# A change to a kernel

A Trainium2 kernel in Tile. Each change is traced through the code before it is run; then its result is given, and at the end why.

## The kernel

This version passes the check below. Parts that the changes do not touch are left out, as marked.

~~~python
from contextlib import ExitStack
import concourse.bass as bass
import concourse.tile as tile
from concourse import mybir
from concourse.bass import ds
from concourse.masks import make_identity, make_upper_triangular
from concourse._compat import with_exitstack
F32 = mybir.dt.float32
I32 = mybir.dt.int32
U32 = mybir.dt.uint32
AF = mybir.ActivationFunctionType
ALU = mybir.AluOpType
AX = mybir.AxisListType
P = 128
NE = 32
# ... lines 16 to 22 stand in the diff
    tc: tile.TileContext,
    x: bass.AP,
    cx: bass.AP,
    Wq: bass.AP,
    bq: bass.AP,
    Wk: bass.AP,
    bk: bass.AP,
    Wv: bass.AP,
    bv: bass.AP,
    Wo: bass.AP,
    bo: bass.AP,
    gamma: bass.AP,
    beta: bass.AP,
    Wg: bass.AP,
    W1: bass.AP,
    W2: bass.AP,
    W3: bass.AP,
    Ws1: bass.AP,
    Ws2: bass.AP,
    Ws3: bass.AP,
    out: bass.AP,
):
    nc = tc.nc
    T, D = x.shape
    B, SK, _ = cx.shape
    HD = Wq.shape[1]
    NH, DH = 16, 64
    NM = HD // P
    KC = D // P
    TB = 512
    NB = T // TB
    NC = TB // P
    HS = Ws1.shape[1]
# ... lines 56 to 69 stand in the diff
    make_identity(nc, ident)
    tri = const.tile([P, P], F32, name="tri")
    make_upper_triangular(nc, tri, diag=False)
    ones = const.tile([P, P], F32, name="ones")
    nc.gpsimd.memset(ones, 1.0)
    tri_in = const.tile([NE, NE], F32, name="tri_in")
    make_upper_triangular(nc, tri_in, diag=True)
    neg_half = const.tile([P, NC], F32, name="neg_half")
    nc.gpsimd.memset(neg_half, -0.5)
    iota_e = const.tile([P, NE], F32, name="iota_e")
# ... lines 80 to 102 stand in the diff
    wg = late.tile([P, KC, NE], F32, name="wg")
    ws13 = late.tile([P, KC, 2, HS], F32, name="ws13")
    ws2 = late.tile([P, HS // P, D], F32, name="ws2")
    bq_s = aw.tile([P, NM], F32, name="bq_s")
    wq = aw.tile([P, KC, HD], F32, name="wq")
    wo = aw.tile([P, NM, D], F32, name="wo")
    kt = aw.tile([P, B, NM, 2 * SK], F32, name="kt")
    nc.gpsimd.memset(kt, 0.0)
    v = aw.tile([SK, B, HD], F32, name="v")
    def load(blk):
        xt = late.tile([P, NC, D], F32, tag="xt", name=f"xt_{blk}", bufs=2)
        nc.sync.dma_start(xt, x[blk * TB : (blk + 1) * TB, :].rearrange("(c p) d -> p c d", p=P))
        return xt
    with tc.tile_pool(name="prep", bufs=1) as prep:
        c_sb = prep.tile([SK, B, D], F32, name="c_sb")
        nc.sync.dma_start(c_sb, cx.rearrange("b s d -> s b d"))
        wk = prep.tile([P, KC, HD], F32, name="wk")
        nc.scalar.dma_start(wk, Wk.rearrange("(k p) f -> p k f", p=P))
        bk_s = prep.tile([P, NM], F32, name="bk_s")
        nc.scalar.dma_start(bk_s, bk)
        xt_0 = load(0)
        wv = prep.tile([P, KC, HD], F32, name="wv")
        nc.sync.dma_start(wv, Wv.rearrange("(k p) f -> p k f", p=P))
        bv_s = prep.tile([1, HD], F32, name="bv_s")
        nc.sync.dma_start(bv_s, bv)
        nc.scalar.dma_start(bo_b, bo.partition_broadcast(P))
        nc.scalar.dma_start(bq_s, bq)
        nc.scalar.dma_start(wq, Wq.rearrange("(k p) f -> p k f", p=P))
        nc.scalar.dma_start(wo, Wo.rearrange("(m p) f -> p m f", p=P))
        nc.scalar.dma_start(beta_b, beta.partition_broadcast(P))
        nc.scalar.dma_start(gamma_b, gamma.partition_broadcast(P))
        nc.scalar.dma_start(wg, Wg.rearrange("(k p) e -> p k e", p=P))
# ... lines 135 to 146 stand in the diff
            for b in range(B):
                nc.tensor.transpose(
                    pt[:, b * SK : (b + 1) * SK], c_sb[:, b, k * P : (k + 1) * P], ident[:SK, :SK]
                )
            nc.vector.tensor_copy(cT[:, k, :], pt[:, : B * SK])
        for m in range(NM):
            pk = bank(f"pk_{m}")
            for k in range(KC):
                nc.tensor.matmul(
                    pk[:, : B * SK],
                    wk[:, k, m * P : (m + 1) * P],
                    cT[:, k, :],
                    start=(k == 0),
                    stop=(k == KC - 1),
                )
            for j in range(2):
                r = slice(j * DH, (j + 1) * DH)
                nc.scalar.activation(
                    kt[r, :, m, j * SK : (j + 1) * SK],
                    pk[r, : B * SK].rearrange("p (b s) -> p b s", b=B),
                    AF.Identity,
                    bias=bk_s[r, m : m + 1],
                )
        for b in range(B):
            for h in range(2):
                cols = slice(h * 512, (h + 1) * 512)
                pv = bank(f"pv_{b}_{h}")
                for k in range(KC):
                    nc.tensor.matmul(
                        pv[:SK, :], cT[:, k, b * SK : (b + 1) * SK], wv[:, k, cols], start=(k == 0), stop=False
                    )
                nc.tensor.matmul(pv[:SK, :], ones[0:1, :SK], bv_s[:, cols], start=False, stop=True)
                nc.vector.tensor_copy(v[:, b, cols], pv[:SK, :])
    wkp = att_stack.enter_context(tc.tile_pool(name="wkp", bufs=2))
    def rstd_of(mv, eps, name):
        ve = sm.tile([P, NC], F32, tag="ve", name=f"ve_{name}")
        nc.gpsimd.tensor_scalar_add(ve, mv[:, :, 1], eps)
        rs = sm.tile([P, NC], F32, tag="rs", name=f"rs_{name}")
        nc.gpsimd.tensor_tensor(rs, ve, neg_half, ALU.pow)
        return rs
    def stats(mv, c, src, name):
        st = sm.tile([P, nc.vector.BN_STATS_DIM], F32, tag="st", name=f"st_{name}")
        nc.vector.bn_stats(st, src)
        nc.vector.bn_aggr(mv[:, c, :], st)
    def normal(dst, src, mv, rs, c):
        nc.vector.tensor_scalar(dst, src, mv[:, c, 0:1], rs[:, c : c + 1], ALU.subtract, ALU.mult)
    def means(name):
        return sm.tile([P, NC, 2], F32, tag="mv", name=f"mv_{name}", bufs=6)
    xts, qbs, qTs, QTs, mvs, probs, aTs, xns, xnTs, ohs, tops = ({} for _ in range(11))
    xts[0] = xt_0
    NT = NB * NC
    HB = 2 * P
    def norm_in(blk):
        xt = xts.pop(blk)
        mv = means(f"1_{blk}")
        for c in range(NC):
            stats(mv, c, xt[:, c, :], f"1_{blk}_{c}")
        rs = rstd_of(mv, 1e-5, f"1_{blk}")
        qb = late.tile([P, NC, D], F32, tag="qb", name=f"qb_{blk}", bufs=3)
        for c in range(NC):
            normal(qb[:, c, :], xt[:, c, :], mv, rs, c)
            nc.gpsimd.tensor_tensor(y0[blk][:, c, :], xt[:, c, :], beta_b, ALU.add)
        qbs[blk] = qb
        mvs[blk] = means(f"2_{blk}")
    def turn_in(blk):
        qb = qbs[blk]
        qT = wkp.tile([P, KC, TB], F32, tag="qT", name=f"qT_{blk}")
        for k in range(KC):
            pt = bank(f"pqT_{blk}_{k}")
            for c in range(NC):
                nc.tensor.transpose(pt[:, c * P : (c + 1) * P], qb[:, c, k * P : (k + 1) * P], ident)
            nc.vector.tensor_copy(qT[:, k, :], pt)
        for c in range(NC):
            nc.gpsimd.tensor_tensor(qb[:, c, :], qb[:, c, :], bo_b, ALU.add)
        qTs[blk] = qT
    def project(hb, ms):
        blk, o = hb // 2, hb % 2 * HB
        if ms[0] == 0:
            QTs[hb] = wkp.tile([P, NM, HB], F32, tag="QT", name=f"QT_{hb}")
        QT = QTs[hb]
        for m in ms:
            if m % 2 == 0:
                pq = bank(f"pq_{hb}_{m}")
# ... lines 230 to 235 left out
    def scores(t):
        b = t * P // (T // B)
        QT, o = QTs[t // 2], t % 2 * P
        probs[t] = []
        for g, (m0, m1) in enumerate(GROUPS):
            n = 2 * (m1 - m0)
            sc = bank(f"sc_{t}_{g}")
            for m in range(m0, m1):
                nc.tensor.matmul(
                    sc[:, (m - m0) * 2 * SK : (m - m0 + 1) * 2 * SK],
                    QT[:, m, o : o + P],
                    kt[:, b, m, :],
                    start=True,
                    stop=True,
                )
            sv = sc[:, : n * SK].rearrange("p (h s) -> p h s", s=SK)
            mx = sm.tile([P, 6], F32, tag="mx", name=f"mx_{t}_{g}")
            nc.vector.tensor_reduce(mx[:, :n], sv, AX.X, ALU.max)
            p = wkp.tile([P, 6, SK], F32, tag="p", name=f"p_{t}_{g}", bufs=7)
            nc.vector.tensor_tensor(
                p[:, :n, :], sv, mx[:, :n].unsqueeze(2).to_broadcast([P, n, SK]), ALU.subtract
            )
            nc.scalar.activation(p[:, :n, :], p[:, :n, :], AF.Exp)
            su = sm.tile([P, 6], F32, tag="su", name=f"su_{t}_{g}")
            nc.vector.tensor_reduce(su[:, :n], p[:, :n, :], AX.X, ALU.add)
            nc.vector.reciprocal(su[:, :n], su[:, :n])
            nc.gpsimd.tensor_tensor(
                p[:, :n, :], p[:, :n, :], su[:, :n].unsqueeze(2).to_broadcast([P, n, SK]), ALU.mult
            )
            probs[t].append(p)
    def attend(t):
        b = t * P // (T // B)
        pr = probs.pop(t)
        aT = wkp.tile([P, NM, P], F32, tag="aT", name=f"aT_{t}")
        aTs[t] = aT
        pTs, pas = {}, {}
        for quad in range(5):
            if quad < 4:
                pp = bank(f"pp_{t}_{quad}")
                for i in range(4):
                    h = 4 * quad + i
                    nc.tensor.transpose(pp[:SK, i * P : (i + 1) * P], pr[h // 6][:, h % 6, :], ident)
                pT = wkp.tile([SK, 4, P], F32, tag="pT", name=f"pT_{t}_{quad}", bufs=5)
                if quad % 2:
                    nc.vector.tensor_copy(pT.rearrange("s h q -> s (h q)"), pp[:SK, :])
                else:
                    nc.scalar.copy(pT.rearrange("s h q -> s (h q)"), pp[:SK, :])
                pTs[quad] = pT
            if quad > 0:
                before = quad - 1
                half = before // 2
                if before % 2 == 0:
                    pas[half] = bank(f"pa_{t}_{half}")
                for i in range(4):
                    h = 4 * before + i
                    m = h // 2 - 4 * half
                    r0 = (h % 2) * DH
                    nc.tensor.matmul(
                        pas[half][r0 : r0 + DH, m * P : (m + 1) * P],
                        v[:, b, h * DH : (h + 1) * DH],
                        pTs[before][:, i, :],
                        start=True,
                        stop=True,
                    )
                if before % 2:
                    nc.scalar.copy(aT[:, 4 * half : 4 * half + 4, :].rearrange("p m q -> p (m q)"), pas[half])
    def output(t):
        blk, c = t // NC, t % NC
        aT, qb = aTs.pop(t), qbs[blk]
        po = bank(f"po_{t}")
        for m in range(NM):
            nc.tensor.matmul(po[:, :D], aT[:, m, :], wo[:, m, :], start=(m == 0), stop=(m == NM - 1))
        nc.vector.tensor_tensor(qb[:, c, :], po[:, :D], qb[:, c, :], ALU.add)
        stats(mvs[blk], c, qb[:, c, :], f"2_{t}")
    def settle(blk):
        y, qb, mv = y0[blk], qbs.pop(blk), mvs.pop(blk)
        rs = rstd_of(mv, 1e-3, f"2_{blk}")
        mv3 = means(f"3_{blk}")
        for c in range(NC):
            normal(qb[:, c, :], qb[:, c, :], mv, rs, c)
            nc.gpsimd.tensor_tensor(qb[:, c, :], qb[:, c, :], gamma_b, ALU.mult)
# ... lines 317 to 329 stand in the diff
            for c in range(NC):
                nc.tensor.transpose(pt[:, c * P : (c + 1) * P], xn[:, c, k * P : (k + 1) * P], ident)
            nc.scalar.copy(xnT[:, k, :], pt)
        xnTs[blk] = xnT
    def choose(blk):
        nonlocal msum
        xnT = xnTs[blk]
        lg = bank(f"lg_{blk}")
        for c in range(NC):
            for k in range(KC):
                nc.tensor.matmul(
                    lg[:, c * NE : (c + 1) * NE],
                    xnT[:, k, c * P : (c + 1) * P],
                    wg[:, k, :],
                    start=(k == 0),
                    stop=(k == KC - 1),
                )
        lv = lg[:, : NC * NE].rearrange("p (c e) -> p c e", e=NE)
        mx = sm.tile([P, NC], F32, tag="rmx", name=f"rmx_{blk}", bufs=2)
        nc.vector.tensor_reduce(mx, lv, AX.X, ALU.max)
        pr = sm.tile([P, NC, NE], F32, tag="pr", name=f"pr_{blk}", bufs=2)
        nc.vector.tensor_tensor(pr, lv, mx.unsqueeze(2).to_broadcast([P, NC, NE]), ALU.subtract)
        nc.scalar.activation(pr, pr, AF.Exp)
        su = sm.tile([P, NC], F32, tag="rsu", name=f"rsu_{blk}", bufs=2)
        nc.vector.tensor_reduce(su, pr, AX.X, ALU.add)
        nc.vector.reciprocal(su, su)
        nc.vector.tensor_tensor(pr, pr, su.unsqueeze(2).to_broadcast([P, NC, NE]), ALU.mult)
        top = sm.tile([P, NC, 8], F32, tag="top", name=f"top_{blk}", bufs=2)
        ti = sm.tile([P, NC, 8], U32, tag="ti", name=f"ti_{blk}", bufs=2)
# ... lines 359 to 365 stand in the diff
            oh,
            iota_e.unsqueeze(1).to_broadcast([P, NK, NE]),
            idx.unsqueeze(2).to_broadcast([P, NK, NE]),
            ALU.is_equal,
        )
        mask = sm.tile([P, NC, NE], F32, tag="mask", name=f"mask_{blk}", bufs=2)
        nc.vector.tensor_reduce(mask, oh.rearrange("p (c k) e -> p c e k", k=TOPK), AX.X, ALU.add)
        cum = sm.tile([P, NC + 1, NE], F32, tag="cum", name=f"cum_{blk}", bufs=2)
        if msum is None:
            nc.vector.memset(cum[:, 0, :], 0.0)
        else:
            nc.vector.tensor_copy(cum[:, 0, :], msum)
# ... lines 378 to 388 stand in the diff
            pf[:, : NC * NE], ones, cum[:, :NC, :].rearrange("p c e -> p (c e)"), start=False, stop=True
        )
        oh4 = oh.rearrange("p (c k) e -> p c k e", k=TOPK)
        nc.vector.tensor_tensor(
            oh4,
            oh4,
            pf[:, : NC * NE].rearrange("p (c e) -> p c e", e=NE).unsqueeze(2).to_broadcast([P, NC, TOPK, NE]),
# ... lines 396 to 421 stand in the diff
        hT = late.tile([P, HS // P, TB], F32, tag="hT", name=f"hT_{blk}")
        for f in range(HS // P):
            ph = [bank(f"ph{i}_{blk}_{f}") for i in range(2)]
            for i in range(2):
                for k in range(KC):
                    nc.tensor.matmul(
                        ph[i],
                        ws13[:, k, i, f * P : (f + 1) * P],
                        xnT[:, k, :],
                        start=(k == 0),
                        stop=(k == KC - 1),
                    )
            sg = late.tile([P, TB], F32, tag="sg", name=f"sg_{blk}_{f}", bufs=2)
            nc.scalar.activation(sg, ph[0], AF.Exp, scale=-1.0)
            nc.vector.tensor_scalar_add(sg, sg, 1.0)
            nc.vector.reciprocal(sg, sg)
            nc.vector.tensor_tensor(sg, ph[0], sg, ALU.mult)
            nc.vector.tensor_tensor(hT[:, f, :], ph[1], sg, ALU.mult)
        ohs[blk, "h"] = hT
    def shared_out(blk):
        hT = ohs.pop((blk, "h"))
        for c2 in range(NC // 2):
            pz = bank(f"pz_{blk}_{c2}")
            for c in range(2):
                for f in range(HS // P):
                    nc.tensor.matmul(
                        pz[:, c * D : (c + 1) * D],
                        hT[:, f, (2 * c2 + c) * P : (2 * c2 + c + 1) * P],
                        ws2[:, f, :],
                        start=(f == 0),
                        stop=(f == HS // P - 1),
                    )
            yv = y0[blk][:, 2 * c2 : 2 * c2 + 2, :].rearrange("p c d -> p (c d)")
            nc.vector.tensor_tensor(yv, pz, yv, ALU.add)
    norm_in(0)
    turn_in(0)
    project(0, range(NM))
    xts[1] = load(1)
    for t in range(NT):
        blk, c = t // NC, t % NC
        scores(t)
        if c == 0 and blk + 1 < NB:
            norm_in(blk + 1)
            if blk + 2 < NB:
                xts[blk + 2] = load(blk + 2)
        if t >= 2:
            output(t - 2)
        if t >= 1:
            attend(t - 1)
        if c == 1 and blk + 1 < NB:
            turn_in(blk + 1)
        if t // 2 + 1 < NT // 2:
            project(t // 2 + 1, range(0, NM // 2) if t % 2 == 0 else range(NM // 2, NM))
        if c == 1 and blk >= 1:
            settle(blk - 1)
        if c == 2 and blk >= 1:
            turn_ffn(blk - 1)
        if c == 3 and blk >= 1:
            choose(blk - 1)
            shared(blk - 1)
        if c == 0 and blk >= 2:
            place(blk - 2)
            shared_out(blk - 2)
    output(NT - 2)
    attend(NT - 1)
    output(NT - 1)
    att_stack.close()
    bw = ctx.enter_context(tc.tile_pool(name="bw", bufs=1, reuse_waits="tile"))
    w13 = bw.tile([P, NE, KC, 2, H], F32, name="w13")
    w2 = bw.tile([P, NE, D], F32, name="w2")
    EG = 8
    for e in range(0, NE, EG):
        nc.sync.dma_start(w13[:, e : e + EG, :, 0, :], W1[e : e + EG].rearrange("e (k p) h -> p e k h", p=P))
        nc.sync.dma_start(w13[:, e : e + EG, :, 1, :], W3[e : e + EG].rearrange("e (k p) h -> p e k h", p=P))
        nc.sync.dma_start(w2[:, e : e + EG, :], W2[e : e + EG].rearrange("e h d -> h e d"))
    settle(NB - 1)
    place(NB - 2)
    shared_out(NB - 2)
    turn_ffn(NB - 1)
    choose(NB - 1)
    shared(NB - 1)
    place(NB - 1)
    shared_out(NB - 1)
    msum_end = const.tile([P, NE], F32, name="msum_end")
# ... lines 506 to 517 stand in the diff
    nc.vector.tensor_copy(nt, n_sh)
    p_end = bank("p_end")
    nc.tensor.matmul(p_end[:NE, 0:1], tri_in, nt, start=True, stop=True)
    end = tb.tile([NE, 1], F32, name="end")
# ... lines 522 to 591 stand in the diff
    def expert_mid(j, gT):
        ph = bank(f"peh_{j}")
        for k in range(KC):
            nc.tensor.matmul(
                ph[:, : 2 * H],
                gT[:, k, :],
                w13f[:, ds(ev[j] * (KC * 2 * H) + k * 2 * H, 2 * H)],
                start=(k == 0),
                stop=(k == KC - 1),
            )
        h = bp.tile([P, H], F32, tag="h", name=f"h_{j}")
        nc.scalar.activation(h, ph[:, :H], AF.Silu)
        nc.vector.tensor_tensor(h, ph[:, H : 2 * H], h, ALU.mult)
        return h
    def expert_turn(j, h):
        pt = bank(f"phT_{j}")
        nc.tensor.transpose(pt[:, :P], h, ident)
        hT = bp.tile([P, P], F32, tag="ehT", name=f"ehT_{j}")
        nc.scalar.copy(hT, pt[:, :P])
        return hT
# ... lines 612 to 667 stand in the diff
    import concourse.bacc as _bacc
    import concourse.tile as _tile
    from concourse import mybir as _mybir
    from concourse.bass_utils import run_bass_kernel_spmd as _run
    given = {k: _np.asarray(a) for k, a in inputs.items()}
    att, ffn = "L0_xattn_", "L0_ffn_"
    def columns(a):
        return a.reshape(-1, P).T
    laid = {
        "x": given["x"].reshape(-1, given["x"].shape[-1]),
        "ctx": given["ctx_1024"],
        "Wq": given[att + "Wq"],
        "bq": columns(given[att + "bq"]),
        "Wk": given[att + "Wk"],
        "bk": columns(given[att + "bk"]),
        "Wv": given[att + "Wv"],
        "bv": given[att + "bv"].reshape(1, -1),
        "Wo": given[att + "Wo"],
        "bo": given[att + "bo"],
        "gamma": given[att + "gamma"],
        "beta": given[att + "beta"],
        "Wg": given[ffn + "Wg"],
        "W1": given[ffn + "W1"],
        "W2": given[ffn + "W2"],
        "W3": given[ffn + "W3"],
        "Ws1": given[ffn + "Ws1"],
        "Ws2": given[ffn + "Ws2"],
        "Ws3": given[ffn + "Ws3"],
    }
    nc = _bacc.Bacc("TRN2", target_bir_lowering=False, num_devices=1)
    arrays, args = {}, []
    for name, a in laid.items():
        a = _np.ascontiguousarray(a)
        arrays[f"in_{name}"] = a
        args.append(nc.dram_tensor(f"in_{name}", a.shape, _mybir.dt.from_np(a.dtype), kind="ExternalInput").ap())
    shape, dtype = _OUT
    o = nc.dram_tensor(
        "out_0", (shape[0] * shape[1], shape[2]), _mybir.dt.from_np(_np.dtype(dtype)), kind="ExternalOutput"
    )
    args.append(o.ap())
    with _tile.TileContext(nc) as tc:
        kernel_body(tc, *args)
    r = _run(nc, [arrays], core_ids=[0])
    return r.results[0]["out_0"].reshape(shape)
~~~

## The check

Each version is built for the chip and then run in the instruction-level simulator with its race detector on. The run must end, and the outputs must be finite and agree with the reference within bounds. A version can fail by a data race, a semaphore race, a deadlock, NaN or inf, wrong values, a read of memory that it has not written, or a refusal by the build. The simulator fills memory that was never written with NaN and refuses most reads of bytes that still belong to an earlier tile. Tile gives a tile its slot at its first write; tiles of one tag take their slots in the order in which the code first writes them, while other ready work may be reordered; a deadlock over slots is found when the kernel is built. The race detector takes semaphore waits and drains, with what follows from them, as order. Queue order serves between TensorE's matmuls and transposes, except in the row-tile case below; on another engine it does not order a compute instruction's write after an earlier compute instruction's read, whatever the distance. It also counts as data races, when nothing orders them, two engines on one PSUM bank and 32-partition quadrant, reads included; two matmuls from different row tiles of one tiling mode into one bank and quadrant; and two Pool instructions in which different Q7 cores both read or both write the same 16 partitions, the cores being counted from each operand's start partition. A wait on an engine's compute instruction covers its earlier compute instructions. Most reads of SBUF or PSUM bytes last written under another tensor's name are refused, padding included.

## Change 1, to the kernel above

~~~diff
--- before.py
+++ after.py
@@ -16,7 +16,8 @@
 SYNC = mybir.DependencyInfo(mybir.DependencyClass.Sync, mybir.DependencyReason.DATA)
 TOPK = 4
 LINES = 33
-WIDE = 8
+PLACES = LINES * P
+AUX = 16
 @with_exitstack
 def kernel_body(
     ctx: ExitStack,
@@ -56,14 +57,15 @@
     H = W1.shape[2]
     CAP = 4 * T * TOPK // NE
     NJ = T * TOPK // P + NE
+    ROW = D + AUX
+    IDX, CODE, WGT, OFF = D, D + TOPK, D + 2 * TOPK, D + 3 * TOPK
     NK = NC * TOPK
     GROUPS = ((0, 3), (3, 6), (6, 8))
     const = ctx.enter_context(tc.tile_pool(name="const", bufs=1))
     dram = ctx.enter_context(tc.tile_pool(name="dram", bufs=1, space=bass.MemoryType.DRAM))
     ps = ctx.enter_context(tc.tile_pool(name="ps", bufs=8, space=bass.MemoryType.PSUM))
-    toks = dram.tile([NE * LINES, P * WIDE], I32, tag="toks", name="toks")
-    xs = dram.tile([T, D], F32, tag="xs", name="xs")
-    ys = dram.tile([NJ * P, D], F32, tag="ys", name="ys")
+    xr = dram.tile([NE * PLACES + P, ROW], F32, tag="xr", name="xr")
+    ys = dram.tile([T * TOPK + NJ * P, D], F32, tag="ys", name="ys")
     def bank(name):
         return ps.tile([P, 512], F32, tag="bank", name=name)
     ident = const.tile([P, P], F32, name="ident")
@@ -80,23 +82,48 @@
     nc.gpsimd.iota(iota_e, [[1, NE]], base=0, channel_multiplier=0, allow_small_or_imprecise_dtypes=True)
     iota_j = const.tile([P, NJ], F32, name="iota_j")
     nc.gpsimd.iota(iota_j, [[1, NJ]], base=0, channel_multiplier=0, allow_small_or_imprecise_dtypes=True)
+    iota_c = const.tile([P, T * TOPK // P], F32, name="iota_c")
+    nc.gpsimd.iota(
+        iota_c,
+        [[TOPK * P, T // P], [1, TOPK]],
+        base=0,
+        channel_multiplier=TOPK,
+        allow_small_or_imprecise_dtypes=True,
+    )
     iota_p = const.tile([P, 1], F32, name="iota_p")
     nc.gpsimd.iota(iota_p, [[0, 1]], base=0, channel_multiplier=1, allow_small_or_imprecise_dtypes=True)
-    lines_e = const.tile([NE, 1], F32, name="lines_e")
-    nc.gpsimd.iota(lines_e, [[0, 1]], base=0, channel_multiplier=LINES, allow_small_or_imprecise_dtypes=True)
-    pos_all = const.tile([P, NB, NC * TOPK], F32, name="pos_all")
-    idx_all = const.tile([P, NB, NC * TOPK], F32, name="idx_all")
-    w_all = const.tile([P, NB, NC * TOPK], F32, name="w_all")
+    first_e = const.tile([NE, 1], F32, name="first_e")
+    nc.gpsimd.iota(
+        first_e,
+        [[0, 1]],
+        base=-NE * PLACES,
+        channel_multiplier=PLACES,
+        allow_small_or_imprecise_dtypes=True,
+    )
+    first_r = const.tile([1, NE], F32, name="first_r")
+    nc.gpsimd.iota(
+        first_r, [[PLACES, NE]], base=0, channel_multiplier=0, allow_small_or_imprecise_dtypes=True
+    )
+    none = const.tile([P, ROW], F32, name="none")
+    nc.gpsimd.memset(none, 0.0)
+    nc.gpsimd.memset(none[:, IDX : IDX + TOPK], -1.0)
+    nc.gpsimd.memset(none[:, OFF : OFF + 1], 1.0)
+    behind = const.tile([P, NJ], F32, name="behind")
+    nc.gpsimd.iota(
+        behind,
+        [[P, NJ]],
+        base=T * TOPK,
+        channel_multiplier=1,
+        allow_small_or_imprecise_dtypes=True,
+    )
+    nones = [nc.sync.dma_start(xr[NE * PLACES :, :], none).ins]
     y0 = [const.tile([P, NC, D], F32, name=f"y0_{b}") for b in range(NB)]
-    toks_flat = toks.rearrange("l (t w) -> (l t) w", w=WIDE)
     scatters = []
     msum = None
     late_stack, att_stack = ExitStack(), ExitStack()
     late = late_stack.enter_context(tc.tile_pool(name="late", bufs=1, side="right"))
     sm = late_stack.enter_context(tc.tile_pool(name="sm", bufs=4, side="right"))
     aw = att_stack.enter_context(tc.tile_pool(name="aw", bufs=1))
-    tok_id = late.tile([P, T // P, WIDE], I32, name="tok_id")
-    nc.gpsimd.iota(tok_id, [[P, T // P], [0, WIDE]], base=0, channel_multiplier=1)
     gamma_b = late.tile([P, D], F32, name="gamma_b")
     beta_b = late.tile([P, D], F32, name="beta_b")
     bo_b = late.tile([P, D], F32, name="bo_b")
@@ -135,12 +162,6 @@
         nc.scalar.dma_start(ws13[:, :, 0, :], Ws1.rearrange("(k p) f -> p k f", p=P))
         nc.scalar.dma_start(ws13[:, :, 1, :], Ws3.rearrange("(k p) f -> p k f", p=P))
         nc.scalar.dma_start(ws2, Ws2.rearrange("(k p) f -> p k f", p=P))
-        zeros = prep.tile([P, NE * LINES], I32, name="zeros")
-        nc.gpsimd.memset(zeros, 0)
-        cleared = nc.sync.dma_start(
-            toks.rearrange("l t -> (l t)").rearrange("(p w f) -> p w f", p=P, w=WIDE),
-            zeros.unsqueeze(1).to_broadcast([P, WIDE, NE * LINES]),
-        )
         cT = prep.tile([P, KC, B * SK], F32, name="cT")
         for k in range(KC):
             pt = bank(f"pcT_{k}")
@@ -317,13 +338,12 @@
             nc.gpsimd.tensor_tensor(y[:, c, :], y[:, c, :], qb[:, c, :], ALU.add)
             stats(mv3, c, y[:, c, :], f"3_{blk}_{c}")
         rs3 = rstd_of(mv3, 1e-5, f"3_{blk}")
-        xn = late.tile([P, NC, D], F32, tag="xn", name=f"xn_{blk}", bufs=2)
+        xn = late.tile([P, NC, ROW], F32, tag="xn", name=f"xn_{blk}", bufs=3)
         for c in range(NC):
-            normal(xn[:, c, :], y[:, c, :], mv3, rs3, c)
-        nc.sync.dma_start(xs[blk * TB : (blk + 1) * TB, :].rearrange("(c p) d -> p c d", p=P), xn)
+            normal(xn[:, c, :D], y[:, c, :], mv3, rs3, c)
         xns[blk] = xn
     def turn_ffn(blk):
-        xn = xns.pop(blk)
+        xn = xns[blk]
         xnT = late.tile([P, KC, TB], F32, tag="xnT", name=f"xnT_{blk}")
         for k in range(KC):
             pt = bank(f"pxn_{blk}_{k}")
@@ -359,7 +379,7 @@
         for c in range(NC):
             nc.vector.max(top[:, c, :], pr[:, c, :])
             nc.vector.max_index(ti[:, c, :], top[:, c, :], pr[:, c, :])
-        idx = idx_all[:, blk, :]
+        idx = sm.tile([P, NK], F32, tag="idx", name=f"idx_{blk}", bufs=3)
         nc.vector.tensor_copy(idx.rearrange("p (c k) -> p c k", k=TOPK), ti[:, :, :TOPK])
         oh = late.tile([P, NK, NE], F32, tag="oh", name=f"oh_{blk}")
         nc.vector.tensor_tensor(
@@ -378,11 +398,11 @@
         for c in range(NC):
             nc.vector.tensor_tensor(cum[:, c + 1, :], cum[:, c, :], mask[:, c, :], ALU.add)
         msum = cum[:, NC, :]
-        ohs[blk], tops[blk] = (oh, mask, cum), top
+        ohs[blk], tops[blk] = (oh, mask, cum, idx), top
     def place(blk):
-        oh, mask, cum = ohs.pop(blk)
-        top = tops.pop(blk)
-        idx, pos = idx_all[:, blk, :], pos_all[:, blk, :]
+        oh, mask, cum, idx = ohs.pop(blk)
+        top, xn = tops.pop(blk), xns.pop(blk)
+        pos = sm.tile([P, NK], F32, tag="pos", name=f"pos_{blk}", bufs=2)
         pf = bank(f"pf_{blk}")
         nc.tensor.matmul(pf[:, : NC * NE], tri, mask.rearrange("p c e -> p (c e)"), start=True, stop=False)
         nc.tensor.matmul(
@@ -396,26 +416,24 @@
             ALU.mult,
         )
         nc.vector.tensor_reduce(pos, oh, AX.X, ALU.add)
-        row = sm.tile([P, NK], I32, tag="row", name=f"row_{blk}", bufs=2)
-        nc.vector.scalar_tensor_tensor(row, idx, float(LINES * P), pos, ALU.mult, ALU.add)
+        row = sm.tile([P, NK], I32, tag="row", name=f"row_{blk}", bufs=3)
+        nc.vector.scalar_tensor_tensor(row, idx, float(PLACES), pos, ALU.mult, ALU.add)
+        fours = [a.rearrange("p (c k) -> p c k", k=TOPK) for a in (idx, iota_c[:, blk * NK : (blk + 1) * NK], pos)]
+        nc.gpsimd.tensor_copy(xn[:, :, IDX : IDX + TOPK], fours[0])
+        nc.gpsimd.tensor_copy(xn[:, :, CODE : CODE + TOPK], fours[1])
+        nc.gpsimd.memset(xn[:, :, OFF:], 0.0)
         nc.vector.scalar_tensor_tensor(
-            w_all[:, blk, :].rearrange("p (c k) -> p c k", k=TOPK),
-            pos.rearrange("p (c k) -> p c k", k=TOPK),
-            float(CAP),
-            top[:, :, :TOPK],
-            ALU.is_lt,
-            ALU.mult,
+            xn[:, :, WGT : WGT + TOPK], fours[2], float(CAP), top[:, :, :TOPK], ALU.is_lt, ALU.mult
         )
         for i in range(NK):
             sct = nc.gpsimd.indirect_dma_start(
-                out=toks_flat,
+                out=xr,
                 out_offset=bass.IndirectOffsetOnAxis(ap=row[:, i : i + 1], axis=0),
-                in_=tok_id[:, blk * NC + i // TOPK, :],
+                in_=xn[:, i // TOPK, :],
                 in_offset=None,
             )
-            tc.declare_no_dep(sct.ins, group="scatter", reason="distinct entries")
-            tc.add_to_no_dep_group("scatter", sct.ins)
-            tc.add_manual_dep(sct.ins, cleared.ins.name, SYNC, reason="the list is cleared first")
+            tc.declare_no_dep(sct.ins, group="rows", reason="distinct rows")
+            tc.add_to_no_dep_group("rows", sct.ins)
             scatters.append(sct.ins)
     def shared(blk):
         xnT = xnTs.pop(blk)
@@ -506,12 +524,30 @@
     nc.vector.tensor_copy(msum_end, msum)
     late_stack.close()
     tb = ctx.enter_context(tc.tile_pool(name="tb", bufs=1))
+    RG = 8
+    def registers(table, j0, engine, most):
+        _, vals = nc.values_load_multi_w_load_instructions(
+            table[0:1, j0 : j0 + RG],
+            engines=[engine],
+            min_val=0,
+            max_val=most,
+            skip_runtime_bounds_check_because="whole numbers by their making",
+        )
+        return vals
+    p_row = bank("p_row")
+    nc.tensor.matmul(p_row[0:1, :NE], ones[:, 0:1], msum_end, start=True, stop=True)
+    ends = tb.tile([1, NE], I32, name="ends")
+    nc.vector.tensor_tensor(ends, p_row[0:1, :NE], first_r, ALU.add)
+    for e0 in range(0, NE, RG):
+        for r in registers(ends, e0, mybir.EngineType.SP, NE * PLACES - P):
+            pad = nc.sync.dma_start(xr[ds(r, P), :], none)
+            tc.declare_no_dep(pad.ins, group="rows", reason="distinct rows")
+            tc.add_to_no_dep_group("rows", pad.ins)
+            nones.append(pad.ins)
     p_cnt = bank("p_cnt")
     nc.tensor.matmul(p_cnt[:NE, 0:1], msum_end, ones[:, 0:1], start=True, stop=True)
-    cnt = tb.tile([NE, 1], F32, name="cnt")
-    nc.vector.tensor_copy(cnt, p_cnt[:NE, 0:1])
     n_up = tb.tile([NE, 1], I32, name="n_up")
-    nc.vector.tensor_scalar_add(n_up, cnt, float(P - 1))
+    nc.vector.tensor_scalar_add(n_up, p_cnt[:NE, 0:1], float(P - 1))
     n_sh = tb.tile([NE, 1], I32, name="n_sh")
     nc.vector.tensor_single_scalar(n_sh, n_up, 7, op=ALU.logical_shift_right)
     nt = tb.tile([NE, 1], F32, name="nt")
@@ -522,70 +558,70 @@
     nc.vector.tensor_copy(end, p_end[:NE, 0:1])
     start = tb.tile([NE, 1], F32, name="start")
     nc.vector.tensor_tensor(start, end, nt, ALU.subtract)
-    p_tot = bank("p_tot")
-    nc.tensor.matmul(p_tot[:, 0:1], ones[:NE, :], nt, start=True, stop=True)
-    last = tb.tile([P, 1], F32, name="last")
-    nc.vector.tensor_scalar_add(last, p_tot[:, 0:1], -1.0)
-    jt = tb.tile([P, NJ], F32, name="jt")
-    nc.vector.tensor_scalar(jt, iota_j, last, None, ALU.min)
     oj = tb.tile([NE, NJ], F32, name="oj")
     oj2 = tb.tile([NE, NJ], F32, name="oj2")
-    nc.vector.tensor_scalar(oj, jt[:NE, :], start, None, ALU.is_ge)
-    nc.vector.tensor_scalar(oj2, jt[:NE, :], end, None, ALU.is_ge)
+    nc.vector.tensor_scalar(oj, iota_j[:NE, :], start, None, ALU.is_ge)
+    nc.vector.tensor_scalar(oj2, iota_j[:NE, :], end, None, ALU.is_ge)
     nc.vector.tensor_tensor(oj, oj, oj2, ALU.subtract)
-    line = tb.tile([NE, 1], F32, name="line")
-    nc.vector.tensor_tensor(line, lines_e, start, ALU.subtract)
-    nt_b = tb.tile([NE, P], F32, name="nt_b")
-    nc.vector.tensor_scalar(nt_b, ones[:NE, :], nt, float(P), ALU.mult, ALU.mult)
+    off = tb.tile([NE, 1], F32, name="off")
+    nc.vector.scalar_tensor_tensor(off, start, -float(P), first_e, ALU.mult, ALU.add)
+    p_r = bank("p_r")
+    nc.tensor.matmul(p_r[0:1, :NJ], off, oj, start=True, stop=True)
+    p_any = bank("p_any")
+    nc.tensor.matmul(p_any[0:1, :NJ], ones[:NE, 0:1], oj, start=True, stop=True)
+    r_off = tb.tile([1, NJ], F32, name="r_off")
+    nc.vector.scalar_tensor_tensor(r_off, iota_j[0:1, :], float(P), p_any[0:1, :NJ], ALU.mult, ALU.mult)
+    nc.vector.tensor_scalar_add(r_off, r_off, float(NE * PLACES))
+    r_tab = tb.tile([1, NJ], I32, name="r_tab")
+    nc.vector.tensor_tensor(r_tab, r_off, p_r[0:1, :NJ], ALU.add)
+    e_col = tb.tile([NE, P], F32, name="e_col")
+    nc.vector.tensor_scalar(e_col, ones[:NE, :], iota_p[:NE, :], None, ALU.mult)
     p_e = bank("p_e")
-    nc.tensor.matmul(p_e[0:1, :NJ], iota_p[:NE, :], oj, start=True, stop=True)
+    nc.tensor.matmul(p_e[:, :NJ], e_col, oj, start=True, stop=True)
+    e_all = tb.tile([P, NJ], F32, name="e_all")
+    nc.vector.tensor_copy(e_all, p_e[:, :NJ])
     e_tab = tb.tile([1, NJ], I32, name="e_tab")
-    nc.vector.tensor_copy(e_tab, p_e[0:1, :NJ])
-    p_base = bank("p_base")
-    nc.tensor.matmul(p_base[:, :NE], nt_b, tri[:NE, :NE], start=True, stop=True)
-    base = tb.tile([P, NE], F32, name="base")
-    nc.vector.tensor_copy(base, p_base[:, :NE])
-    g_tab = tb.tile([P, NJ], I32, name="g_tab")
-    for j0 in range(0, NJ, P):
-        n = min(P, NJ - j0)
-        p_l = bank(f"p_l_{j0}")
-        nc.tensor.matmul(p_l[:n, 0:1], oj[:, j0 : j0 + n], line, start=True, stop=True)
-        jc = tb.tile([P, 1], F32, name=f"jc_{j0}")
-        nc.vector.tensor_scalar(jc, iota_p, float(j0), last, ALU.add, ALU.min)
-        li = tb.tile([P, 1], I32, name=f"li_{j0}")
-        nc.vector.tensor_tensor(li[:n, :], p_l[:n, 0:1], jc[:n, :], ALU.add)
-        lt = tb.tile([P, P, WIDE], I32, name=f"lt_{j0}")
-        got = nc.gpsimd.indirect_dma_start(
-            out=lt[:n].rearrange("l t w -> l (t w)"),
-            out_offset=None,
-            in_=toks,
-            in_offset=bass.IndirectOffsetOnAxis(ap=li[:n, 0:1], axis=0),
-        )
-        for s in scatters:
-            tc.add_manual_dep(got.ins, s.name, SYNC, reason="reads what was scattered")
-        lf = tb.tile([P, P], F32, name=f"lf_{j0}")
-        nc.vector.tensor_copy(lf[:n, :], lt[:n, :, 0])
-        p_t = bank(f"p_t_{j0}")
-        nc.tensor.transpose(p_t[:, :n], lf[:n, :], ident[:n, :n])
-        nc.vector.tensor_copy(g_tab[:, j0 : j0 + n], p_t[:, :n])
-    bp = ctx.enter_context(tc.tile_pool(name="bp", bufs=3))
+    nc.vector.tensor_copy(e_tab, e_all[0:1, :])
+    bp_stack = ExitStack()
+    bp = bp_stack.enter_context(tc.tile_pool(name="bp", bufs=3))
     w13f = w13.rearrange("p e k i h -> p (e k i h)")
     w2f = w2.rearrange("p e d -> p (e d)")
-    RG = 8
-    ev = []
+    ev, groups, sents = [], {}, []
     def fetch(j):
-        g = bp.tile([P, D], F32, tag="g", name=f"g_{j}", bufs=6)
-        nc.gpsimd.indirect_dma_start(
-            out=g,
-            out_offset=None,
-            in_=xs,
-            in_offset=bass.IndirectOffsetOnAxis(ap=g_tab[:, j : j + 1], axis=0),
+        if j % RG:
+            return
+        g = bp.tile([P, RG, ROW], F32, tag="g", name=f"g_{j}")
+        for i, r in enumerate(registers(r_tab, j, mybir.EngineType.SP, NE * PLACES)):
+            got = nc.sync.dma_start(g[:, i, :], xr[ds(r, P), :])
+            for x in scatters + nones:
+                tc.add_manual_dep(got.ins, x.name, SYNC, reason="reads what was scattered")
+        ev.extend(registers(e_tab, j, mybir.EngineType.PE, NE - 1))
+        eq = bp.tile([P, RG, TOPK], F32, tag="eq", name=f"eq_{j}")
+        nc.vector.tensor_tensor(
+            eq,
+            g[:, :, IDX : IDX + TOPK],
+            e_all[:, j : j + RG].unsqueeze(2).to_broadcast([P, RG, TOPK]),
+            ALU.is_equal,
         )
-        return g
-    def expert_in(j, g):
+        cw = bp.tile([P, RG, 2, TOPK], F32, tag="cw", name=f"cw_{j}")
+        nc.vector.tensor_tensor(
+            cw,
+            g[:, :, CODE : CODE + 2 * TOPK].rearrange("p g (i k) -> p g i k", k=TOPK),
+            eq.unsqueeze(2).to_broadcast([P, RG, 2, TOPK]),
+            ALU.mult,
+        )
+        own = bp.tile([P, RG, 2], F32, tag="own", name=f"own_{j}")
+        nc.vector.tensor_reduce(own, cw, AX.X, ALU.add)
+        out_of = bp.tile([P, RG], F32, tag="out_of", name=f"out_of_{j}")
+        nc.vector.tensor_tensor(out_of, g[:, :, OFF], behind[:, j : j + RG], ALU.mult)
+        place_ = bp.tile([P, RG], I32, tag="place", name=f"place_{j}")
+        nc.vector.tensor_tensor(place_, own[:, :, 0], out_of, ALU.add)
+        groups[j // RG] = g, own, place_
+    def expert_in(j, _):
+        g = groups[j // RG][0]
         pt = bank(f"pgT_{j}")
         for k in range(KC):
-            nc.tensor.transpose(pt[:, k * P : (k + 1) * P], g[:, k * P : (k + 1) * P], ident)
+            nc.tensor.transpose(pt[:, k * P : (k + 1) * P], g[:, j % RG, k * P : (k + 1) * P], ident)
         gT = bp.tile([P, KC, P], F32, tag="gT", name=f"gT_{j}")
         nc.vector.tensor_copy(gT.rearrange("p k t -> p (k t)"), pt[:, :D])
         return gT
@@ -612,56 +648,46 @@
     def expert_out(j, hT):
         py = bank(f"py_{j}")
         nc.tensor.matmul(py[:, :D], hT, w2f[:, ds(ev[j] * D, D)], start=True, stop=True)
-        y = bp.tile([P, D], F32, tag="y", name=f"y_{j}", bufs=4)
-        nc.vector.tensor_copy(y, py[:, :D])
-        nc.sync.dma_start(ys[j * P : (j + 1) * P, :], y)
+        y = bp.tile([P, D], F32, tag="y", name=f"y_{j}", bufs=6)
+        _, own, place_ = groups[j // RG]
+        i = j % RG
+        nc.vector.tensor_scalar(y, py[:, :D], own[:, i, 1:2], None, ALU.mult)
+        sent = nc.gpsimd.indirect_dma_start(
+            out=ys,
+            out_offset=bass.IndirectOffsetOnAxis(ap=place_[:, i : i + 1], axis=0),
+            in_=y,
+            in_offset=None,
+        )
+        tc.declare_no_dep(sent.ins, group="results", reason="distinct places")
+        tc.add_to_no_dep_group("results", sent.ins)
+        sents.append(sent.ins)
     steps = [expert_in, expert_mid, expert_turn, expert_out]
-    FIRST = 3
+    FIRST = RG
     made = {}
     for j in range(NJ + FIRST + len(steps)):
         if j < NJ:
-            if j % RG == 0:
-                _, vals = nc.values_load_multi_w_load_instructions(
-                    e_tab[0:1, j : j + RG],
-                    engines=[mybir.EngineType.PE],
-                    min_val=0,
-                    max_val=NE - 1,
-                    skip_runtime_bounds_check_because="a sum of a one-hot column times 0..31",
-                )
-                ev.extend(vals)
             made[j, 0] = fetch(j)
         for i, step in enumerate(steps):
             jj = j - FIRST - i
             if 0 <= jj < NJ:
                 made[jj, i + 1] = step(jj, made.pop((jj, i)))
-    for blk in range(NB):
-        oh = bp.tile([P, NK, NE], F32, tag="oh", name=f"ohc_{blk}", bufs=2)
-        nc.vector.tensor_tensor(
-            oh,
-            iota_e.unsqueeze(1).to_broadcast([P, NK, NE]),
-            idx_all[:, blk, :].unsqueeze(2).to_broadcast([P, NK, NE]),
-            ALU.is_equal,
-        )
-        nc.vector.tensor_tensor(oh, oh, base.unsqueeze(1).to_broadcast([P, NK, NE]), ALU.mult)
-        yb = bp.tile([P, NK], F32, tag="yb", name=f"yb_{blk}", bufs=2)
-        nc.vector.tensor_reduce(yb, oh, AX.X, ALU.add)
-        yrow = bp.tile([P, NK], I32, tag="yrow", name=f"yrow_{blk}", bufs=NB)
-        nc.vector.tensor_tensor(yrow, yb, pos_all[:, blk, :], ALU.add)
-        y = y0[blk]
-        for c in range(NC):
-            for k in range(TOPK):
-                i = c * TOPK + k
-                g = bp.tile([P, D], F32, tag="gy", name=f"gy_{blk}_{i}", bufs=8)
-                nc.gpsimd.indirect_dma_start(
-                    out=g,
-                    out_offset=None,
-                    in_=ys,
-                    in_offset=bass.IndirectOffsetOnAxis(ap=yrow[:, i : i + 1], axis=0),
-                )
-                nc.vector.scalar_tensor_tensor(
-                    y[:, c, :], g, w_all[:, blk, i : i + 1], y[:, c, :], ALU.mult, ALU.add
-                )
-        nc.sync.dma_start(out[blk * TB : (blk + 1) * TB, :].rearrange("(c p) d -> p c d", p=P), y)
+    bp_stack.close()
+    tl = ctx.enter_context(tc.tile_pool(name="tl", bufs=4))
+    HC = NC // 2
+    ysk = ys[: T * TOPK, :].rearrange("(b c p k) d -> b p c k d", c=HC, p=P, k=TOPK)
+    for hb in range(2 * NB):
+        blk, c0 = hb // 2, hb % 2 * HC
+        g = tl.tile([P, HC, TOPK, D], F32, tag="gy", name=f"gy_{hb}")
+        got = nc.sync.dma_start(g, ysk[hb])
+        for x in sents:
+            tc.add_manual_dep(got.ins, x.name, SYNC, reason="reads what was scattered")
+        y = y0[blk][:, c0 : c0 + HC, :]
+        nc.gpsimd.tensor_tensor(g[:, :, 0, :], g[:, :, 0, :], g[:, :, 1, :], ALU.add)
+        nc.vector.tensor_tensor(g[:, :, 2, :], g[:, :, 2, :], g[:, :, 3, :], ALU.add)
+        nc.vector.tensor_tensor(y, y, g[:, :, 2, :], ALU.add)
+        nc.vector.tensor_tensor(y, y, g[:, :, 0, :], ALU.add)
+        r0 = hb * HC * P
+        nc.scalar.dma_start(out[r0 : r0 + HC * P, :].rearrange("(c p) d -> p c d", p=P), y)
 _OUT = ((4, 1024, 256), "float32")
 def kernel(**inputs):
     import numpy as _np
~~~

### Trace

1. The hunks, in order.
- Constants: `WIDE` goes; `PLACES` = 33·128 = 4224 and `AUX` = 16 arrive.
- Shapes: `ROW` = 272; IDX, CODE, WGT, OFF = 256, 260, 264, 268. `toks` and `xs` become `xr` [135296, 272]; `ys` grows to 16384 + 160·128 = 36864 rows.
- Const pool: `iota_c`, `first_e`, `first_r`, `none` and `behind` come; `pos_all`, `idx_all`, `w_all` and `lines_e` go. One DMA fills the last 128 rows of `xr`.
- Prep: `zeros` and `cleared` go.
- `settle`, `turn_ffn`: `xn` widens to 272 columns with 3 slots, and its store goes.
- `choose`, `place`: `idx`, `pos` and `row` come from `sm`; the scatter now sends whole rows.
- After `late` closes: 32 padding DMAs with SP registers, and new tables `r_tab`, `e_all`.
- `fetch`: groups of 8 tiles by register-addressed DMA. `expert_out`: weighted rows scattered to `ys`.
- Tail: contiguous loads of `ys`, four-way sums, stores.

2. Are the new scatter rows fully written? Columns 0..255 come from `normal(xn[:, c, :D], ...)`. `IDX` fills 256..259, `CODE` 260..263, the `scalar_tensor_tensor` fills 264..267, and `memset(xn[:, :, OFF:], 0.0)` fills 268..271. All four are traced before the scatter that reads `xn[:, i // TOPK, :]`. The transposes read only k·128 up to 255. No column is left as NaN.

3. Do scatter and padding rows collide? A token chooses an expert once, so pos ≤ 4095 and row = 4224·e + pos. `ends` = count + 4224·e, and each pad covers 128 rows from there. With count 4096 the pad ends at 4224·e + 4224, just at the next expert's first row. For e = 31 the largest r is 31·4224 + 4096 = 135040 = `NE * PLACES - P`, as given. Members of group "rows" are therefore disjoint. The first `nones` DMA is not in the group and writes rows 135168..135295, outside every other write.

4. Table check. For a tile j of expert e, `oj` is one-hot: `p_any` = 1, `r_off` = 128j + 135168, and `p_r` = −128·start + 4224e − 135168. The sum is 4224e + 128(j − start). First tile: start = 0, e = 0, r = 0. A middle one with e = 5, start 20, j = 21 gives 21120 + 128. Past the last tile `oj` is all zero, so r = 135168, the `none` rows. All values are whole and below 2^24. The last row read for an expert lies below count + 128, inside the pad. So every read row has a writer.

5. Are those reads ordered? Each `got` gets `for x in scatters + nones: tc.add_manual_dep(got.ins, x.name, SYNC, ...)`, which covers 128 scatters and 33 fills. The Trainium skill says that only the completion semaphore orders a dependent DMA; a Sync dependency supplies such a wait.

6. Decode. `eq` compares four ids with the tile's expert. A real row matches one slot k, so `own[...,0]` = 512·chunk + 4p + k, token·4 + k. `iota_c` has 32·4 = 128 columns, and block 7 takes 112..127. A padding row has ids −1 and OFF 1, so its place is 16384 + 128j + p, up to 36863, the last row of `ys`. No two rows share a place, and each of the 16384 true places is written once. A padding row holds zeros and weight 0, hence finite. Weight for pos ≥ CAP is 0, as the removed `w_all` had it.

7. Tail order: `ysk` is "(b c p k) d" with c = 2, p = 128, k = 4, so b = 16 = `2 * NB`, matching token·4 + k. Each load waits for all 160 `sents`. The Pool sum into `g[:, :, 0, :]` and the Vector sum into slice 2 touch different bytes; the last addition needs Pool's result through a tracked dependency.

8. Slots over the expert loop: `fetch` acts at j = 0, 8, 16, 24. Group 0 is last used by `expert_out(7)` at trip 7 + 8 + 3 = 18. Group 3 needs its slot at trip 24, and groups 0, 1, 2 fit three slots. Could SP hang on this? SP issues the pads and `got`s and waits for PE, Vector and Pool; those need earlier SP loads only. The y stores moved from SP to Pool, and y has six slots. No cycle appears. Trip 171, the last, runs `expert_out(160)` never, since `0 <= jj < NJ`; trip 170 runs tile 159.

9. Slots in the main loop: `settle(b)` comes at c = 1 of block b + 1 and `place(b)` at c = 0 of block b + 2, so about two `xn` live at once against three. At the end `settle(7)` precedes `place(6)`: two again. `idx` and `row` have three slots, `pos` two, and each is used up inside `place`.

10. Space at the main loop. HS and SK are not printed; the groups of three suggest SK above 64, and 77 with HS = 256 is assumed. In bytes: const 37792, `aw` 52512, `wkp` 56000, `late` 57344, `sm` about 5312; total 208960 against about 208 KiB, the Trainium skill's usable space. Growth is about 5 KB, mainly `xn` +4864. It fits by about 4 KB under these sizes, but HS rests on unseen input shapes. After `late` closes, `bw` (98304), const and `bp` (`g` 26112 and small tags) are far below.

11. Operand legality. `ends`, `r_off`, `r_tab` and `n_up` each have one PSUM input, which the Trainium skill allows for VectorE. Pool operands (`xn`, `fours`, `g`, `none`) are all SBUF. All starts are partition 0, so no quadrant mismatch arises. `cw` has three free dims, as `oh4` already has. `iota` with base −135168 and step 4224 uses larger constants than before; the Trainium skill does not say their width. The slice `xr[ds(r, P), :]` with `most` = 135168 ends at 135296, the row count.

12. Registers: PE values for three groups may live at once, 24 against 16 before; SP needs 8 at a time. The Trainium skill does not give the register count, so this stays a small risk.

13. Removed names: `base`, `last`, `cleared`, `tok_id`, `xs`, `g_tab` and `jt` have no user left in printed lines. `e_tab` reads `e_all[0:1, :]`, written before. PSUM tiles each take their own bank, so `p_any` and `p_r` do not collide.

14. Weighing: no certain fault was found. The riskiest new access is the group load `xr[ds(r, P), :]`, closed by the pad of 128 rows at `ends` together with the manual dependencies on `scatters + nones`. The remaining doubt is space and builder limits, ranked as a build refusal. The forecast is that the version passes.

Verdict before the run: it passes the check (chance of passing: 74 in 100).

### Result

The version passed the check. It also gave the right result on a Trainium2 chip.

## Why change 1 passed

A near version failed with a data race:

~~~text
RaceCondition: Single-core race (core 0)
WRITE(ys_64) without proper synchronization with prior op WRITE(ys_64) that updates DMASW4_49 to 304, but this WRITE only waited on DMASW4_49 >= 288. Both are SDMA packets (numbered per (queue, engine) ring, over the whole run, in the order their producers registered them): prior is packet #148 on SWDGE queue 0 (qPoolDynamic) engine 7; current is packet #152 on SWDGE queue 0 (qPoolDynamic) engine 5: different SDMA engines of one queue, and nothing but a waited semaphore orders packets across engines. Remedy: wait the earlier DMA's semaphore before issuing the later one, or keep every packet of [cut]
[cut]
~~~

From that version to this one:

~~~diff
--- before.py
+++ after.py
@@ -66,5 +66,5 @@
     ps = ctx.enter_context(tc.tile_pool(name="ps", bufs=8, space=bass.MemoryType.PSUM))
     xr = dram.tile([NE * PLACES + P, ROW], F32, tag="xr", name="xr")
-    ys = dram.tile([T * TOPK + P, D], F32, tag="ys", name="ys")
+    ys = dram.tile([T * TOPK + NJ * P, D], F32, tag="ys", name="ys")
     def bank(name):
         return ps.tile([P, 512], F32, tag="bank", name=name)
@@ -108,7 +108,9 @@
     nc.gpsimd.memset(none, 0.0)
     nc.gpsimd.memset(none[:, IDX : IDX + TOPK], -1.0)
+    nc.gpsimd.memset(none[:, OFF : OFF + 1], 1.0)
+    behind = const.tile([P, NJ], F32, name="behind")
     nc.gpsimd.iota(
-        none[:, OFF : OFF + 1],
-        [[0, 1]],
+        behind,
+        [[P, NJ]],
         base=T * TOPK,
         channel_multiplier=1,
@@ -611,6 +613,8 @@
         own = bp.tile([P, RG, 2], F32, tag="own", name=f"own_{j}")
         nc.vector.tensor_reduce(own, cw, AX.X, ALU.add)
+        out_of = bp.tile([P, RG], F32, tag="out_of", name=f"out_of_{j}")
+        nc.vector.tensor_tensor(out_of, g[:, :, OFF], behind[:, j : j + RG], ALU.mult)
         place_ = bp.tile([P, RG], I32, tag="place", name=f"place_{j}")
-        nc.vector.tensor_tensor(place_, own[:, :, 0], g[:, :, OFF], ALU.add)
+        nc.vector.tensor_tensor(place_, own[:, :, 0], out_of, ALU.add)
         groups[j // RG] = g, own, place_
     def expert_in(j, _):
~~~

Result rows are scattered to `ys` under `tc.declare_no_dep(sent.ins, group="results", reason="distinct places")`, so Tile adds no dependency between their writes of `ys`; only the reuse of the six `y` slots orders scatters six or more tiles apart. The declared reason holds only if no place repeats across all 160 tiles.

Real rows have distinct places: `own[:, :, 0]` decodes token·4 + k, which is 0 to 16383, each once. Padding rows are the delicate part. They all come from copies of `none`, so by themselves they cannot tell tiles apart. `nc.vector.tensor_tensor(out_of, g[:, :, OFF], behind[:, j : j + RG], ALU.mult)` separates them: OFF is 1 on padding and 0 on real rows, and `behind` holds 16384 + 128j + p, up to 36863, the last row of `ys`.

In the near version `none` itself held 16384 + p in OFF, and `ys` had only 128 spare rows. A padding row keeps the value of its partition in `none`, wherever in a tile it is read, so the q-th padding rows (q from 0) of any two tiles both went to row 16384 + q. The message shows two writes of `ys_64` on different SDMA engines, the later waiting for 288 where 304 was needed; as no other places repeat, they are padding rows of two tiles' scatters. The deciding rule is in the message and on the DMA page of the Trainium skill: only a waited semaphore orders packets across engines. That version on a chip: not run.

The trace in hindsight. Step 6 decided it: "No two rows share a place" is the property the near version lacked. Step 6 did not quote the `declare_no_dep` that makes it necessary, and step 14 ranked the `xr` load as riskier.

Step 9 is false at "so about two `xn` live at once": in code order `place(b)` at c = 0 of block b + 2 comes before `settle(b + 1)` at c = 1, so one is live there. Two occur only at the end, where `settle(NB - 1)` precedes `place(NB - 2)`.

Step 10 rested on guessed HS and SK. The pass settles that the build found space and registers (step 12), and that the `iota` constants of step 11 gave right results.

To carry over. Where scatters are declared free of dependencies because their places are distinct, compute the places of padding rows too, across all tiles and not only within one.
